# A change to a kernel

A Trainium2 kernel in raw Bass. Each change is traced through the code before it is run; then its result is given, and at the end why.

## The inputs

From the reference program:

~~~python
kernel_name = 'mk_adaln_ffn_d4_seqx_r4_0440f0'
~~~

The reference program's inputs, by name, type and shape:

~~~text
x: float32 [64, 64, 256]
itok_B_0_7: int32 [64]
condB_zX: float32 [64]
condB_zY: float32 [64]
condB_zR: float32 [64]
itok_B_0_30: int32 [64]
L0_cond_weight: float32 [8, 256, 256]
L0_cond_bias: float32 [8, 256]
L0_ffn_cn_w1: float32 [256, 256]
L0_ffn_cn_b1: float32 [256]
L0_ffn_cn_w2: float32 [256, 128]
L0_ffn_cn_b2: float32 [128]
L0_ffn_cn_w3: float32 [128, 64]
L0_ffn_cn_b3: float32 [64]
L0_ffn_cn_w4: float32 [64, 1]
L0_ffn_cn_b4: float32 [1]
L0_ffn_gc_w1: float32 [256, 128]
L0_ffn_gc_b1: float32 [128]
L0_ffn_gc_w2: float32 [128, 64]
L0_ffn_gc_b2: float32 [64]
L0_ffn_gc_w3: float32 [64, 1]
L0_ffn_gc_b3: float32 [1]
L0_ffn_adaptive_range: float32 [1]
L1_ffn_W_in: float32 [256, 1024]
L1_ffn_b_in: float32 [1024]
L1_ffn_W_out: float32 [1024, 256]
L1_ffn_b_out: float32 [256]
L2_cond_W: float32 [32, 256, 256]
L2_cond_b: float32 [32, 256]
L2_ffn_w1: float32 [256, 1024]
L2_ffn_b1: float32 [1024]
L2_ffn_w2: float32 [1024, 256]
L2_ffn_b2: float32 [256]
L3_cond_W1: float32 [256, 1024]
L3_cond_b1: float32 [1024]
L3_cond_W2: float32 [1024, 192]
L3_cond_b2: float32 [192]
L3_cond_We: float32 [8, 1024, 64]
L3_cond_be: float32 [8, 64]
L3_ffn_router_w: float32 [256, 8]
L3_ffn_router_b: float32 [8]
L3_ffn_sw1: float32 [256, 512]
L3_ffn_sb1: float32 [512]
L3_ffn_sw2: float32 [512, 256]
L3_ffn_sb2: float32 [256]
L3_ffn_rw1: float32 [8, 256, 512]
L3_ffn_rb1: float32 [8, 512]
L3_ffn_rw2: float32 [8, 512, 256]
L3_ffn_rb2: float32 [8, 256]
~~~

## The kernel

This version passes the check below. Parts that the changes do not touch are left out, as marked.

~~~python
import concourse.bass as bass
from concourse import mybir
ALU = mybir.AluOpType
ACT = mybir.ActivationFunctionType
F32 = mybir.dt.float32
F32R = mybir.dt.float32r
BF16 = mybir.dt.bfloat16
I32 = mybir.dt.int32
U32 = mybir.dt.uint32
AX = mybir.AxisListType
ds, ts = bass.ds, bass.ts
class Names(dict):
# ... lines 13 to 15 left out
BATCH, SEQ, D = 64, 64, 256
# ... lines 17 to 19 left out
NC = T // CH
BPC = CH // SEQ
# ... lines 22 to 28 left out
def segments(eng, cuts, body):
    for lo, hi in zip(cuts, cuts[1:]):
        if hi - lo == 1:
            body(lo, lo)
        else:
            with eng.Fori(lo, hi) as step:
                body(step, lo)
# ... lines 36 to 39 left out
def per_batch(ap, n=BPC):
# ... lines 41 to 68 left out
    m.base = (nc.sbuf_base + 31) // 32 * 32
# ... lines 70 to 94 left out
def prepare(nc, m, d, sem):
# ... lines 96 to 119 left out
    with nc.psum_tensor("prep_psum", [P, 5, 512], F32) as ps:
# ... lines 121 to 167 left out
        with nc.Block() as block:
# ... lines 169 to 179 left out
            def _(dve):
# ... lines 181 to 208 left out
                for name in ("cnw1", "cnw2", "cnw3", "cnw4"):
                    nc.vector.tensor_tensor(m[name + "L"][:], stage[name][:],
                                            m[name + "H"][:].bitcast(F32), ALU.subtract)
# ... lines 212 to 226 left out
def layer0(nc, m, d, sem):
# ... lines 228 to 253 left out
    with nc.psum_tensor("l0_tok", [P, CH], F32) as ps_tok, nc.psum_tensor("l0_turn", [P, CH], F32) as ps_turn, \
# ... lines 255 to 267 left out
        def _(pe):
            def pair(c, rep, q):
# ... lines 270 to 273 left out
                for b in (c * BPC + 2 * q, c * BPC + 2 * q + 1):
# ... lines 275 to 286 left out
            def body(j, rep):
# ... lines 288 to 307 left out
                if rep < NC + 2:
                    if rep >= 1:
                        pe.wait_ge(sem.g_act, j)
                    if rep < NC:
                        pe.wait_ge(sem.sums, j + 1)
                        for k in range(KD):
                            last = nc.tensor.matmul(ps_g[:, 0:BPC], gcw1[:, k], gsum[:, j % 2, ts(k, BPC)], start=k == 0, stop=k == KD - 1)
# ... lines 315 to 358 left out
            segments(pe, CUTS, body)
        @block.scalar
        def _(act):
# ... lines 362 to 366 left out
            def body(j, rep):
# ... lines 368 to 382 left out
                if rep < NC + 2:
# ... lines 384 to 390 left out
                    if rep < NC:
                        last = nc.scalar.activation(g1, ps_g[:, 0:BPC], ACT.Gelu, bias=bias(m, "gc_b1"), scale=1.0 / SEQ)
# ... lines 393 to 426 left out
            segments(act, CUTS, body)
        @block.vector
        def _(dve):
            def cond(c, rep):
                if rep >= 2:
                    dve.wait_ge(sem.g_mm, c - 1)
                for h in range(KD):
                    dve.wait_ge(sem.turn_mm, KD * c + h + 1)
                    nc.vector.tensor_tensor(by_batch(m.Y[:, h, ds(c * CH, CH)]), by_batch(ps_turn[:]),
                                            per_batch(m.cond0[:, ds(h * BATCH + c * BPC, BPC)]), ALU.add)\
# ... lines 437 to 440 left out
                for h in range(KD):
                    last = nc.vector.tensor_reduce(gsum[:, c % 2, ts(h, BPC)], by_batch(m.Y[:, h, ds(c * CH, CH)]), AX.X, ALU.add)
                last.then_inc(sem.sums, 1)
            def body(j, rep):
                upd = within(rep - 4, 0, NITEM)
                u = j - 4
                if rep < NITEM:
                    for h in range(KD):
# ... lines 449 to 451 left out
                        nc.vector.tensor_tensor(m.h1L[:, j % 2, h], m.h1F[:, h], m.h1H[:, j % 2, h].bitcast(F32),
                                                ALU.subtract).then_inc(sem.h1_low, 1)
                if upd:
# ... lines 455 to 460 left out
                    nc.vector.scalar_tensor_tensor(by_batch(m.cs[:]), by_batch(m.th[:]), sc(m, m.AMUL),
                                                   per_batch(m.coupl_b[:, ds(uc * BPC, BPC)]), ALU.mult, ALU.add)\
# ... lines 463 to 465 left out
                if within(rep - 1, 0, NITEM):
# ... lines 467 to 470 left out
                    nc.vector.tensor_tensor(m.h2L[:, i % 2], m.h2F[:], m.h2H[:, i % 2].bitcast(F32), ALU.subtract)\
                      .then_inc(sem.h2_low, 1)
                if within(rep - 2, 0, NITEM):
# ... lines 474 to 477 left out
                    nc.vector.tensor_tensor(m.h3L[:, i % 2], m.h3F[:], m.h3H[:, i % 2].bitcast(F32), ALU.subtract)\
                      .then_inc(sem.h3_low, 1)
                if within(rep - 2, 0, NC):
                    i = j - 2
                    dve.wait_ge(sem.g_act, j + 1)
                    nc.vector.tensor_scalar(m.coupl_b[:, ds(i * BPC, BPC)], tg, sc(m, m.GMUL), sc(m, m.TENTH),
# ... lines 484 to 486 left out
                if upd:
# ... lines 488 to 491 left out
                    nc.vector.tensor_tensor(m.Y[:, 1, ds(uc * CH, CH)], m.Y[:, 1, ds(uc * CH, CH)], m.t1[:], ALU.subtract)\
# ... lines 493 to 500 left out
            segments(dve, CUTS, body)
        @block.gpsimd
        def _(pool):
            def low(c, done, made, at):
                for h in range(KD):
                    pool.wait_ge(made, 2 * at + h + 1)
                    pool.tensor_tensor(m.YL[:, h, ds(c * CH, CH)], m.Y[:, h, ds(c * CH, CH)],
                                       m.YH[:, h, ds(c * CH, CH)].bitcast(F32), ALU.subtract).then_inc(done, 1)
            def body(j, rep):
                upd = within(rep - 4, 0, NITEM)
                u = j - 4
                if upd:
                    uc = u % NC
                    pool.wait_ge(sem.cs_done, u + 1)
                    if rep - 4 >= 1:
                        pool.wait_ge(sem.y_upd, 2 * u)
                    pool.tensor_tensor(m.t1[:], m.cs[:], m.Y[:, 0, ds(uc * CH, CH)], ALU.mult).then_inc(sem.t1_done, 1)
                if rep + 2 < NC:
                    low(j + 2, sem.yl_cond, sem.yh_cond, j + 2)
                if upd and rep - 4 < LAST_SPLIT:
                    low(uc, sem.yl_upd, sem.yh_upd, u)
            low(0, sem.yl_cond, sem.yh_cond, 0)
            low(1, sem.yl_cond, sem.yh_cond, 1)
            segments(pool, CUTS, body)
FF1 = 1024
KF1 = FF1 // P
def layer1(nc, m, d, sem):
# ... lines 528 to 609 left out
    with nc.psum_tensor("l1_lap", [P, 2, CH], F32) as ps_lap, nc.psum_tensor("l1_u", [P, 2, CH], F32) as ps_u, \
            nc.psum_tensor("l1_wt", [P, 2, 1024], BF16) as ps_w, nc.Block() as block:
        @block.tensor
        def _(pe):
            def body(c, rep):
                pe.wait_ge(sem.x1_sum, 2 * c + 2)
                for h in range(KD):
                    if rep >= 1:
                        pe.wait_ge(sem.du_a, 2 * c - 1 + h)
                    for k in range(KD):
                        nc.tensor.matmul(ps_lap[:, h], m.lap[:, k, ts(h, P)], m.X[:, k, ds(c * CH, CH)],
                                         start=k == 0, stop=k == KD - 1)
                    x = by_batch(m.X[:, h, ds(c * CH, CH)])
                    u = by_batch(ps_u[:, h])
                    nc.tensor.matmul(u[:, :, 1:64], m.ident[:], x[:, :, 0:63], start=True, stop=False)
                    nc.tensor.matmul(u[:, :, 1:63], m.ident[:], x[:, :, 2:64], start=False, stop=False)
                    nc.tensor.matmul(u[:, :, 0:1], m.ident[:], x[:, :, 1:2], start=False, stop=False)
                    nc.tensor.matmul(u[:, :, 0:64:63], m.ident[:], x[:, :, 1:63:61], start=False, stop=True)\
                      .then_inc(sem.lap_mm, 1)
# ... lines 629 to 637 left out
            segments(pe, [1, NC], body)
# ... lines 639 to 657 left out
        def _(dve):
# ... lines 659 to 676 left out
            def body(c, rep):
                if rep + 1 < NC:
                    add(c + 1, rep + 1)
                for h in range(KD):
                    i = 2 * c + h
                    dve.wait_ge(sem.lap_mm, i + 1)
                    nc.vector.tensor_tensor(by_batch(m.ub[:, h]), by_batch(ps_u[:, h]), per_batch(zY[:, ds(c * BPC, BPC)]), ALU.mult)
                    nc.vector.tensor_tensor(by_batch(m.ab[:, h]), by_batch(ps_lap[:, h]), per_batch(zX[:, ds(c * BPC, BPC)]), ALU.mult)\
# ... lines 685 to 707 left out
            segments(dve, [2, NC - 1, NC], body)
            dve.wait_ge(sem.w1_dve, 6)
        @block.gpsimd
        def _(pool):
            def body(c, rep):
                for h in range(KD):
                    i = 2 * c + h
                    x = by_batch(m.X[:, h, ds(c * CH, CH)])
                    pool.wait_ge(sem.x1_sum, i + 1)
                    pool.tensor_tensor(by_batch(m.cb[:, h]), x, per_batch(zR[:, ds(c * BPC, BPC)]), ALU.mult).then_inc(sem.du_c, 1)
                    pool.wait_ge(sem.du_c, 2 * i + 1)
                    at = apart(pool, c * BPC)
                    pool.tensor_tensor(by_batch(m.cb[:, h]), per_batch(m.zk[:, ds(at, BPC)]), by_batch(m.cb[:, h]),
                                       ALU.subtract).then_inc(sem.du_c, 1)
                    if rep >= 1:
                        pool.wait_ge(sem.du_done, i - 1)
                    pool.wait_ge(sem.du_c, 2 * i + 2)
                    at = apart(pool, c * CH)
                    pool.tensor_tensor(m.db[:, h], m.cb[:, h], m.X[:, h, ds(at, CH)], ALU.mult).then_inc(sem.du_d, 1)
            segments(pool, range(NC + 1), body)
    with nc.psum_tensor("l1_red", [P, CH], F32) as ps, nc.Block() as block:
        reduce_part(block, ps, m.mx1[:], SX, ISX, 1)
    with nc.psum_tensor("l1_h", [P, 4, CH], F32) as ps_h, nc.Block() as block:
        @block.tensor
        def _(pe):
            def body(c, rep):
                pe.wait_ge(sem.q_done, 2 * c + 2)
                for j in range(KF1):
                    t = c * KF1 + j
                    if rep >= 1 or j >= 4:
                        pe.wait_ge(sem.hid_act, t - 3)
                    for k in range(KD):
                        for n, q in enumerate((m.qH, m.qL)):
                            last = nc.tensor.matmul(ps_h[:, j % 4], m.w_in[:, k, ts(j, P)], q[:, c % 2, k],
                                                    start=k == 0 and n == 0, stop=k == KD - 1 and n == 1)
                    last.then_inc(sem.hid_mm, 1)
            segments(pe, [0, 1, NC], body)
        @block.scalar
        def _(act):
            def body(c, rep):
                for j in range(KF1):
                    t = c * KF1 + j
                    act.wait_ge(sem.hid_mm, t + 1)
                    t = apart(act, t)
                    nc.scalar.activation(m.hid[:, t], ps_h[:, j % 4], ACT.Gelu, bias=bias(m, "b_in", j),
                                         scale=s1[:, DEQ][:, j:j + 1]).then_inc(sem.hid_act, 1)
            segments(act, [0, NC], body)
        @block.vector
        def _(dve):
            def quantize(c, rep):
                for h in range(KD):
# ... lines 759 to 766 left out
                    nc.vector.tensor_scalar(m.qH[:, c % 2, h], t, MAGIC, None, ALU.subtract).then_inc(sem.q_dve, 1)
                    dve.wait_ge(sem.q_dve, 3 * i + 3)
                    nc.vector.scalar_tensor_tensor(m.qL[:, c % 2, h], t, MAGIC, m.qH[:, c % 2, h], ALU.subtract, ALU.subtract)\
                      .then_inc(sem.q_done, 1)
            def body(c, rep):
                if rep + 1 < NC:
                    quantize(c + 1, rep + 1)
                for j in range(KF1):
                    t = c * KF1 + j
                    dve.wait_ge(sem.hid_act, t + 1)
                    t = apart(dve, t)
                    nc.vector.tensor_reduce(m.mx2[:, ds(t, 1)], m.hid[:, t], AX.X, ALU.max, apply_absolute_value=True)\
                      .then_inc(sem.hid_max, 1)
            quantize(0, 0)
            segments(dve, [0, 1, NC - 1, NC], body)
# ... lines 782 to 784 left out
    with nc.psum_tensor("l1_o", [P, 2, KD, CH], F32) as ps_o, nc.Block() as block:
        AHEAD = 3
        @block.scalar
        def _(act):
# ... lines 789 to 798 left out
            def body(c, rep):
                for k in range(KF1):
                    t = c * KF1 + k
                    if rep < NC - 1 or k + AHEAD < KF1:
                        magic(t + AHEAD)
                    act.wait_ge(sem.g_scaled, t + 1)
                    t = apart(act, t)
                    nc.scalar.activation(m.gH[:, k % GS], m.hid[:, t], ACT.Identity).then_inc(sem.g_high, 1)
                    if rep >= 1 and k == 2:
                        result(c - 1, rep - 1)
            for t in range(AHEAD):
                magic(t)
            segments(act, range(NC + 1), body)
            result(NC - 1, NC - 1)
        def low(eng, t, k, used, done):
# ... lines 814 to 817 left out
            eng.tensor_tensor(m.gL[:, k % GS], m.hid[:, t], m.gH[:, k % GS].bitcast(F32), ALU.subtract).then_inc(done, 1)
        @block.gpsimd
        def _(pool):
# ... lines 821 to 826 left out
            def body(c, rep):
                for k in range(1, KF1, 2):
                    low(pool, c * KF1 + k, k, rep >= 1 or k >= GS, sem.g_low_odd)
                    if rep >= 1 and k == 3:
                        result(c - 1, rep - 1)
            segments(pool, [0, 1, NC], body)
            result(NC - 1, NC - 1)
        @block.vector
        def _(dve):
# ... lines 836 to 839 left out
            def body(c, rep):
                for k in range(KF1):
                    t = c * KF1 + k
                    if rep < NC - 1 or k < KF1 - 1:
                        clip(t + 1)
                    dve.wait_ge(sem.g_clip, t + 1)
                    if rep >= 1 or k >= GS:
                        dve.wait_ge(sem.g_mm1, t - GS + 1)
                    nc.vector.tensor_scalar(m.hid[:, t], m.hid[:, t], MAGIC, s1[:, WOUT_A][:, k:k + 1], ALU.subtract, ALU.mult)\
                      .then_inc(sem.g_scaled, 1)
                    if k % 2 == 1:
                        low(dve, t - 1, k - 1, rep >= 1 or k - 1 >= GS, sem.g_low)
            clip(0)
            segments(dve, [0, 1, NC - 1, NC], body)
        @block.tensor
        def _(pe):
            def body(c, rep):
                if rep >= 2:
                    pe.wait_ge(sem.o1_act, 2 * c - 2)
                for k in range(KF1):
                    t = c * KF1 + k
                    pe.wait_ge((sem.g_low, sem.g_low_odd)[k % 2], c * (KF1 // 2) + k // 2 + 1)
                    for h in range(KD):
                        for n, g in enumerate((m.gH, m.gL)):
                            last = nc.tensor.matmul(ps_o[:, c % 2, h], m.w_out[:, k, ts(h, P)], g[:, k % GS],
                                                    start=k == 0 and n == 0, stop=k == KF1 - 1 and n == 1)
                    last.then_inc(sem.g_mm1, 1)
            segments(pe, [0, 1, 2, NC], body)
def split_weights(nc, m, sem, loads, loaded, high, low):
    with nc.Block() as block:
# ... lines 870 to 875 left out
        def _(dve):
# ... lines 877 to 879 left out
            for n, (stage, _, hi, lo) in enumerate(loads):
                dve.wait_ge(high, n + 1)
                nc.vector.tensor_tensor(lo[:], stage, hi[:].bitcast(F32), ALU.subtract).then_inc(low, 1)
            dve.wait_ge(low, len(loads))
def layer2(nc, m, d, sem):
# ... lines 885 to 889 left out
    place(nc, m, "cw2", [P, BPC, KD, D], F32, W + 68 * KB)
# ... lines 891 to 904 left out
    with nc.psum_tensor("l2_tok", [P, CH], F32) as ps_tok, nc.psum_tensor("l2_turn", [P, CH], F32) as ps_turn, \
# ... lines 906 to 908 left out
        def _(sp):
            def body(c, rep):
                for b in range(BPC):
                    i = sp.value_load(m.ids2[0:1, ds(c * BPC + b, 1)], min_val=0, max_val=31)
                    if rep >= 1:
                        sp.wait_ge(sem.tok2_mm, (c - 1) * PAIRS + b // 2 + 1)
                    i = apart(sp, i)
                    sp.dma_start(m.cw2[:, b], d.c2_w[ds(i, 1)].rearrange("e (k p) o -> p (e k) o", p=P))\
                      .then_inc(sem.cw2_loaded[b], 16)
            segments(sp, [0, 1, NC], body)
        @block.tensor
        def _(pe):
# ... lines 921 to 938 left out
            def body(c, rep):
                pe.wait_ge(sem.y2_low, 2 * c + 2)
                for j in range(KF1):
                    if rep >= 1 or j >= 4:
                        pe.wait_ge(sem.h2a_act, c * KF1 + j - 3)
                    for k in range(KD):
                        last = products(nc, ps_h[:, j % 4], [w[:, k, ts(j, P)] for w in w1],
                                        [y[:, c % 2, k] for y in (m.y2H, m.y2L)], k == 0, k == KD - 1)
                    last.then_inc(sem.h2a_mm, 1)
                if rep + 1 < NC:
                    cond(c + 1, rep + 1)
                if rep >= 1:
                    pe.wait_ge(sem.x3_sum, 2 * c)
                for k in range(KF1):
                    pe.wait_ge(sem.h2a_low, c * KF1 + k + 1)
                    for h in range(KD):
                        last = products(nc, ps_o[:, h], [w[:, k, ts(h, P)] for w in w2],
                                        (m.h2H_[:, k], m.h2L_[:, k]), k == 0, k == KF1 - 1)
                    last.then_inc(sem.o2_mm, 1)
            cond(0, 0)
            segments(pe, [0, 1, NC - 1, NC], body)
        @block.scalar
        def _(act):
# ... lines 962 to 967 left out
            def body(c, rep):
                for j in range(KF1):
                    act.wait_ge(sem.h2a_mm, c * KF1 + j + 1)
                    if rep >= 1:
                        act.wait_ge(sem.o2_mm, (c - 1) * KF1 + j + 1)
                    if rep >= 1 or j >= 4:
                        act.wait_ge(sem.h2a_low, c * KF1 + j - 3)
                    nc.scalar.activation(m.h2H_[:, j], ps_h[:, j % 4], ACT.Relu, bias=bias(m, "f2_b1", j))
                    nc.scalar.activation(m.h2F_[:, j % 4], ps_h[:, j % 4], ACT.Relu, bias=bias(m, "f2_b1", j))\
                      .then_inc(sem.h2a_act, 1)
                if rep + 1 < NC:
                    cond(c + 1, rep + 1)
            cond(0, 0)
            segments(act, [0, 1, NC - 1, NC], body)
        @block.vector
        def _(dve):
# ... lines 984 to 988 left out
            def cond(c, rep):
                for h in range(KD):
# ... lines 991 to 996 left out
                    nc.vector.tensor_tensor(by_batch(m.y2F[:, h]), by_batch(ps_turn[:]),
                                            per_batch(m.cond2[:, ds(h * BATCH + c * BPC, BPC)]), ALU.add)\
# ... lines 999 to 1002 left out
                for h in range(KD):
                    dve.wait_ge(sem.y2_high, 2 * c + h + 1)
                    nc.vector.tensor_tensor(m.y2L[:, c % 2, h], m.y2F[:, h], m.y2H[:, c % 2, h].bitcast(F32), ALU.subtract)\
# ... lines 1006 to 1012 left out
            def body(c, rep):
                if rep + 1 < NC:
                    copy_x(c + 1, rep + 1)
                if rep >= 1:
                    result(c - 1, rep - 1)
                for j in range(KF1):
                    dve.wait_ge(sem.h2a_act, c * KF1 + j + 1)
                    nc.vector.tensor_tensor(m.h2L_[:, j], m.h2F_[:, j % 4], m.h2H_[:, j].bitcast(F32), ALU.subtract)\
                      .then_inc(sem.h2a_low, 1)
                if rep + 1 < NC:
                    cond(c + 1, rep + 1)
            copy_x(0, 0)
            cond(0, 0)
            segments(dve, [0, 1, NC - 1, NC], body)
# ... lines 1027 to 1031 left out
PART = 64
# ... lines 1033 to 1036 left out
def layer3_shared(nc, m, d, sem, z_rows):
    W = m.work
    for name, shape, at in (("c3w1H", [KD, FF1], 0), ("c3w1L", [KD, FF1], 8), ("w2H", [2, KF1, D], 16),
                            ("w2L", [2, KF1, D], 32),
# ... lines 1041 to 1045 left out
    place(nc, m, "we", [P, 2, KF1, PART], F32, W + 48 * KB)
# ... lines 1047 to 1071 left out
    w1, w2, sw1, sw2 = (m.c3w1H, m.c3w1L), (m.w2H, m.w2L), (m.sw1H, m.sw1L), (m.sw2H, m.sw2L)
    SHARED = D - PART
    split_weights(nc, m, sem, ((m.st3a[:], d.c3_w1.rearrange("(k p) n -> p k n", p=P), *w1),
                               (m.st3b[:], d.c3_w2.rearrange("(k p) n -> p k n", p=P), *[w[:, 0, :, 0:SHARED] for w in w2]),
                               (m.st3b[:], None, *[w[:, 1, :, 0:SHARED] for w in w2]),
# ... lines 1077 to 1080 left out
    STEPS, RANKS_READ = 25, 20
    with nc.psum_tensor("l3_h", [P, 4, CH], F32) as ps_h, nc.psum_tensor("l3_o", [P, KD, CH], F32) as ps_o, \
# ... lines 1083 to 1085 left out
        def _(sp):
            sp.dma_start(m.rw[:], d.rw.rearrange("(k p) n -> p k n", p=P)).then_inc(sem.r_loaded, 16)
            sp.dma_start(m.rb[:], d.rb.partition_broadcast(P)).then_inc(sem.r_loaded, 16)
            def body(c, rep):
                for b in range(BPC):
                    i = sp.value_load(m.ids0[0:1, ds(c * BPC + b, 1)], min_val=0, max_val=7)
                    if rep >= 1 or b >= 2:
                        sp.wait_ge(sem.we_low, c * BPC + b - 1)
                    i = apart(sp, i)
                    sp.dma_start(m.we[:, b % 2], d.we[ds(i, 1)].rearrange("e (k p) o -> p (e k) o", p=P))\
                      .then_inc(sem.we_loaded[b % 2], 16)
            segments(sp, [0, 1, NC], body)
        @block.tensor
        def _(pe):
            def body(c, rep):
# ... lines 1101 to 1104 left out
                        if j < 4:
                            if rep == 1:
                                pe.wait_ge(sem.h3a_act, KF1)
                            elif rep >= 2 and j < 2:
                                pe.wait_ge(sem.x4_sum, 2 * (c - 1))
                            elif rep >= 2:
                                pe.wait_ge(sem.sh_act, KS * (c - 1))
                        else:
                            pe.wait_ge(sem.h3a_act, c * KF1 + j - 3)
                        for k in range(KD):
                            last = products(nc, ps_h[:, j % 4], [w[:, k, ts(j, P)] for w in w1],
                                            [x[:, c % 2, k] for x in (m.x3H, m.x3L)], k == 0, k == KD - 1)
                        last.then_inc(sem.h3a_mm, 1)
                if shared:
                    pe.wait_ge(sem.z_low, 2 * c)
                    if not main:
                        pe.wait_ge(sem.x4_sum, 2 * (NC - 1))
                        pe.wait_ge(sem.sh_act, KS * (NC - 1))
                    for j in range(KS):
                        if main:
                            pe.wait_ge(sem.h3a_act, c * KF1 + j + 5)
                        for k in range(KD):
                            last = products(nc, ps_h[:, j], [w[:, k, ts(j, P)] for w in sw1],
                                            (m.zH[:, k], m.zL[:, k]), k == 0, k == KD - 1)
# ... lines 1129 to 1134 stand in the diff
                            last = nc.tensor.matmul(ps_e[:, 0, ts(q, NE)], m.zF[:, k, ts(q, P)], m.rw[:, k],
                                                    start=k == 0, stop=k == KD - 1)
                    last.then_inc(sem.r_mm, 1)
                    for g in range(2):
                        for q in range(2):
                            for h in range(KD):
                                last = nc.tensor.transpose(ps_o[:, g, ts(q * KD + h, P)], m.zF[:, h, ts(2 * g + q, P)], m.ident[:])
# ... lines 1142 to 1148 stand in the diff
                    nc.tensor.matmul(ps_e[:, 1, 0:32], m.before[:], m.hsum[:].rearrange("p q e -> p (q e)"), start=True, stop=True)
                    nc.tensor.matmul(ps_e[:, 1, 32:64], m.ones1[:], m.hsum[:].rearrange("p q e -> p (q e)"), start=True, stop=True)\
                      .then_inc(sem.rank_mm, 1)
                    second(c, main, 0)
                if main:
                    if not shared:
                        pe.wait_ge(sem.ye_act, 1)
                    turn(c, 0)
                    if shared:
                        pe.wait_ge(sem.rt_step, (c - 1) * STEPS + RANKS_READ)
                    batches(c, rep, 1)
                    batches(c, rep, 2)
                    turn(c, 1)
                    batches(c, rep, 3)
                    turn(c, 2)
                if shared:
                    second(c, main, 1)
                if main:
                    if not shared:
                        pe.wait_ge(sem.ye_act, PAIRS)
                    turn(c, 3)
            def batches(c, rep, q):
                if q >= 2:
                    pe.wait_ge(sem.ye_act, c * PAIRS + q - 1)
                for b in (2 * q, 2 * q + 1):
                    if b % 2 == 1 and q >= 2:
                        pe.wait_ge(sem.ye_act, c * PAIRS + q)
                    pe.wait_ge(sem.we_low, c * BPC + b + 1)
                    for k in range(KF1):
                        if b == 0:
                            pe.wait_ge(sem.h3a_low, c * KF1 + k + 1)
                        last = products(nc, ps_e[0:SEQ, q % 2, ts(b % 2, D)], [h[:, k, ts(b, SEQ)] for h in (m.h3aH, m.h3aL)],
                                        [w[:, b % 2, k] for w in w2], k == 0, k == KF1 - 1)
                    last.then_inc(sem.e_mm, 1)
            def second(c, main, h):
                for k in range(KS):
                    pe.wait_ge(sem.sh_low, KS * (c - 1) + k + 1)
                    if main and k == KS - 1:
                        if h == 0:
                            pe.wait_ge(sem.zt_act, 2 * c)
# ... lines 1189 to 1191 left out
                last.then_inc(sem.s2_mm, 1)
            def turn(c, q):
# ... lines 1194 to 1196 left out
                last.then_inc(sem.t3_mm, 1)
            segments(pe, CUTS, body)
        @block.scalar
        def _(act):
            def body(c, rep):
                main, shared = rep < NC, rep >= 1
                if main:
                    for j in range(KF1):
                        act.wait_ge(sem.h3a_mm, c * KF1 + j + 1)
                        if rep >= 1:
                            act.wait_ge(sem.e_mm, c * BPC)
                        if j >= 4:
                            act.wait_ge(sem.h3a_low, c * KF1 + j - 3)
                        elif rep >= 2:
                            act.wait_ge(sem.sh_low, KS * (c - 1))
                        elif rep == 1:
                            act.wait_ge(sem.h3a_low, KF1)
# ... lines 1214 to 1216 left out
                if shared:
                    for j in range(KS):
                        act.wait_ge(sem.sh_mm, KS * (c - 1) + j + 1)
                        if rep >= 2:
                            act.wait_ge(sem.s2_mm, 2 * (c - 1))
                        if main:
                            act.wait_ge(sem.h3a_low, c * KF1 + j + 5)
                        else:
                            act.wait_ge(sem.sh_low, KS * (NC - 1))
                        nc.scalar.activation(m.shH[:, j], ps_h[:, j], ACT.Gelu, bias=bias(m, "sb1", j))
                        nc.scalar.activation(m.h3aF[:, j], ps_h[:, j], ACT.Gelu, bias=bias(m, "sb1", j))\
                          .then_inc(sem.sh_act, 1)
                    for g in range(2):
                        act.wait_ge(sem.zt_mm, 2 * (c - 1) + g + 1)
                        if rep >= 2:
                            act.wait_ge(sem.scattered, 128 * (c - 1))
                        nc.scalar.copy(m.zt[:, 2 * g:2 * g + 2].rearrange("p q n -> p (q n)"), ps_o[:, g]).then_inc(sem.zt_act, 1)
                if main:
                    for q in range(PAIRS):
                        act.wait_ge(sem.e_mm, c * BPC + 2 * q + 2)
                        if rep >= 1 or q >= 2:
                            act.wait_ge(sem.t3_mm, c * PAIRS + q - 1)
                        nc.scalar.copy(m.ye[:, q % 2].rearrange("p b n -> p (b n)"), ps_e[0:SEQ, q % 2]).then_inc(sem.ye_act, 1)
            segments(act, CUTS, body)
        @block.vector
        def _(dve):
            def split_x(c, rep):
                if rep >= 2:
                    dve.wait_ge(sem.h3a_mm, (c - 1) * KF1)
                for h in range(KD):
                    nc.vector.tensor_copy(m.x3H[:, c % 2, h], m.X[:, h, ds(c * CH, CH)]).then_inc(sem.x3_high, 1)
                for h in range(KD):
# ... lines 1249 to 1259 stand in the diff
                    if rep + 1 < NC:
                        split_x(c + 1, rep + 1)
                    for j in range(KF1):
                        dve.wait_ge(sem.h3a_act, c * KF1 + j + 1)
# ... lines 1264 to 1270 stand in the diff
                        nc.vector.tensor_tensor(m.shL[:, j], m.h3aF[:, j], m.shH[:, j].bitcast(F32), ALU.subtract)\
# ... lines 1272 to 1285 stand in the diff
                    dve.wait_ge(sem.t3_mm, PAIRS * (c + 1))
                    nc.vector.tensor_scalar(m.zF[:, 0], ps_o[:, 0], bias(m, "c3_b2"), None, ALU.add).then_inc(sem.z_done, 1)
                    nc.vector.tensor_tensor(by_batch(m.zF[:, 1]), by_batch(ps_o[:, 1]), per_batch(m.cond3[:, ds(c * BPC, BPC)]),
                                            ALU.add).then_inc(sem.z_done, 1)
                    for h in range(KD):
                        dve.wait_ge(sem.z_done, 2 * c + h + 1)
                        nc.vector.tensor_copy(m.zH[:, h], m.zF[:, h]).then_inc(sem.z_high, 1)
                    for h in range(KD):
                        dve.wait_ge(sem.z_high, 2 * c + h + 1)
                        nc.vector.tensor_tensor(m.zL[:, h], m.zF[:, h], m.zH[:, h].bitcast(F32), ALU.subtract)\
                          .then_inc(sem.z_low, 1)
            n = [0]
            def step(c, i):
                i.then_inc(sem.rt_step, 1)
                n[0] += 1
                dve.wait_ge(sem.rt_step, c * STEPS + n[0])
            def route_a(c, rep):
                n[0] = 0
                rank = m.rank8[:].unsqueeze(1).broadcast_to([P, PAIRS, NE])
                biggest = m.rmax[:].broadcast_to([P, PAIRS, NE])
                def first_of_max(hot, x):
                    step(c, nc.vector.tensor_reduce(m.rmax[:], x[:], AX.X, ALU.max))
                    step(c, nc.vector.tensor_tensor(m.rtmp[:], x[:], biggest, ALU.is_equal))
                    step(c, nc.vector.tensor_tensor(m.rtmp[:], m.rtmp[:], rank, ALU.mult))
# ... lines 1310 to 1317 left out
                nc.vector.tensor_tensor(m.hsum[:], m.hac[:], m.hbc[:], ALU.add).then_inc(sem.hot_done, 1)
# ... lines 1319 to 1322 left out
            def route_b(c, rep):
                at = c * PAIRS
                dve.wait_ge(sem.rank_mm, c + 1)
# ... lines 1326 to 1332 left out
                if rep >= 1:
                    dve.wait_ge(sem.scattered, 128 * c)
                step(c, nc.vector.tensor_copy(m.posc[:], m.posf[:]))
                nc.vector.tensor_copy(m.pos[:, ds(at, PAIRS)], m.posc[:]).then_inc(sem.pos_done, 1)
                assert n[0] == STEPS, n[0]
            def result(c, h):
                dve.wait_ge(sem.s2_mm, 2 * c + h + 1)
                x = m.X[:, h, ds(c * CH, CH)]
                nc.vector.scalar_tensor_tensor(x, ps_h[:, h], bias(m, "sb2", h), x, ALU.add, ALU.add).then_inc(sem.x4_sum, 1)
            dve.wait_ge(sem.iota_done, 2)
            nc.vector.tensor_copy(m.rank8[:], m.rank8i[:]).then_inc(sem.rank_const, 1)
            nc.vector.tensor_copy(m.free_row[:], m.base_i[:]).then_inc(sem.rank_const, 1)
            dve.wait_ge(sem.r_loaded, 32)
            split_x(0, 0)
            dve.wait_ge(sem.rank_const, 2)
            segments(dve, CUTS, body)
            dve.wait_ge(sem.x4_sum, 2 * NC)
        @block.gpsimd
        def _(pool):
            pool.iota(m.rank8i[:], pattern=[[-1, NE]], base=NE, channel_multiplier=0).then_inc(sem.iota_done, 1)
            pool.iota(m.base_i[:], pattern=[[REGION, NE]], base=0, channel_multiplier=0).then_inc(sem.iota_done, 1)
            pool.memset(m.before[:], 1.0).then_inc(sem.before_done, 1)
            pool.wait_ge(sem.before_done, 1)
            pool.affine_select(out=m.before[:], in_=m.before[:], compare_op=ALU.is_gt, fill=0.0, base=0,
                               pattern=[[1, P]], channel_multiplier=-1).then_inc(sem.before_done, 1)
            def scatter(c):
                pool.wait_ge(sem.pos_done, c + 1)
                pool.wait_ge(sem.zt_act, 2 * (c + 1))
                for q in range(PAIRS):
# ... lines 1362 to 1376 stand in the diff
    for half, src, k in ((0, d.ew1, KD), (1, d.ew2, KS)):
        i = 2 * e + half
        if i >= 1:
            pool.wait_ge(sem.ew_low, i)
        pool.dma_start(m.ew[:].rearrange("p (k n) -> p k n", k=k), src[e].rearrange("(k p) n -> p k n", p=P))\
            .then_inc(sem.ew_loaded, 16)
        hi, lo = (t[:, e, ts(half, N1)] for t in (m.ewH, m.ewL))
        pool.wait_ge(sem.ew_loaded, 16 * (i + 1))
        pool.tensor_copy(hi, m.ew[:]).then_inc(sem.ew_high, 1)
        pool.wait_ge(sem.ew_high, i + 1)
        pool.tensor_tensor(lo, m.ew[:], hi.bitcast(F32), ALU.subtract).then_inc(sem.ew_low, 1)
def layer3_tables(nc, m, d, sem, z_rows):
    W = m.work
    at = W + 136 * KB
    for name, shape, dt in (("prob", [TT_, NE], F32), ("rt2", [TT_, NE], F32), ("rt", [TT_, 1], F32), ("lanef", [1], F32),
                            ("lanei", [1], I32), ("tiles", [NE], F32), ("upto", [NE], F32), ("gap", [NE], F32), ("base_f", [NE], F32),
                            ("past", [NE], F32), ("sum1", [1], F32), ("shift", [NE], F32), ("posw", [TT_, 2], F32), ("tab", [2], F32), ("lane32", [1], F32), ("tabf", [2 * P], F32),
                            ("b1raw", [HS], F32), ("b2raw", [D], F32), ("b1all", [HS], F32R), ("b2all", [D], F32R)):
        place(nc, m, name, [P] + shape, dt, at)
        at += max(32, 4 * shape[0] * (shape[1] if len(shape) > 1 else 1))
    assert at <= W + 150 * KB
    place(nc, m, "zeros", [P, D], F32, W + 150 * KB)
    place(nc, m, "b1t", [40, HS], F32R, W + 155 * KB)
    place(nc, m, "sel", [40, 4, P], F32R, W + 157 * KB)
# ... lines 1401 to 1409 left out
    with nc.psum_tensor("l3_tab", [P, CH], F32) as ps, nc.Block() as block:
# ... lines 1411 to 1430 left out
        def _(dve):
# ... lines 1432 to 1437 left out
            step(nc.vector.tensor_tensor(m.prob[:], m.logits[:], wide(m.rt), ALU.subtract))
            step(nc.vector.tensor_copy(m.base_f[:], m.base_i[:]))
            step(nc.vector.tensor_tensor(m.tiles[:], m.free_row[:], m.base_f[:], ALU.subtract))
            step(nc.vector.tensor_scalar(m.tiles[:], m.tiles[:], 1.0 / P, 0.5 - 0.5 / P, ALU.mult, ALU.add))
            step(nc.vector.tensor_scalar(m.tiles[:], m.tiles[:], MAGIC, None, ALU.add))
            step(nc.vector.tensor_scalar(m.tiles[:], m.tiles[:], MAGIC, None, ALU.subtract))
# ... lines 1444 to 1461 left out
            step(nc.vector.tensor_scalar(m.lane32[32:64, :], m.lanef[32:64, :], 32.0, None, ALU.subtract))
# ... lines 1463 to 1471 left out
            step(nc.vector.tensor_tensor(m.shift[:], m.upto[:], m.tiles[:], ALU.subtract))
            step(nc.vector.scalar_tensor_tensor(m.shift[:], m.shift[:], float(P), m.base_f[:], ALU.mult, ALU.subtract))
# ... lines 1474 to 1480 left out
            for raw, all_, t in ((m.b1raw, m.b1all, m.b1t), (m.b2raw, m.b2all, m.b2t)):
                step(nc.vector.tensor_copy(all_[0:40, :], raw[0:40, :]))
                step(nc.vector.tensor_copy(t[:], raw[0:40, :]))
                step(nc.vector.tensor_tensor(t[32:40, :], raw[32:40, :], all_[32:40, :].bitcast(F32), ALU.subtract))
# ... lines 1485 to 1498 left out
def layer3_experts(nc, m, d, sem, z_rows, e_rows):
# ... lines 1500 to 1508 left out
    def steps(eng, body):
        segments(eng, FOURS, lambda s, rep: [body(4 * s + u, 4 * rep + u, s) for u in range(4)])
    with nc.psum_tensor("ex_z", [P, CH], F32) as ps_z, nc.psum_tensor("ex_h", [P, 2, CH], F32) as ps_h, \
# ... lines 1512 to 1514 left out
        def _(sp):
# ... lines 1516 to 1521 left out
            segments(sp, [0, 1, NSLOT // 4], lambda s, rep: [rows(4 * s + u, 4 * rep + u) for u in range(4)])
# ... lines 1523 to 1563 left out
            def body(t, rep, turn):
                if rep + 1 < NSLOT:
                    turn_in(t + 1, rep + 1, turn + (rep % 4 + 1) // 4)
                if rep < NSLOT:
                    first(t, rep)
                if within(rep - 1, 0, NSLOT):
                    turn_hidden(t - 1, rep - 1)
                if within(rep - 2, 0, NSLOT):
                    second(t - 2, rep - 2)
# ... lines 1573 to 1580 left out
            def body(t, rep, turn):
                if rep < NSLOT:
                    act.wait_ge(sem.eh_mm, t + 1)
                    if rep >= 2:
                        act.wait_ge(sem.ex_mm, t - 1)
                    nc.scalar.activation(m.ehF[:, rep % 2], ps_h[:, rep % 2], ACT.Gelu).then_inc(sem.eh_act, 1)
                if within(rep - 1, 0, NSLOT):
                    i = t - 1
                    act.wait_ge(sem.ex_mm, i + 1)
                    if rep - 1 >= 2:
                        act.wait_ge(sem.eo_mm, i - 1)
                    nc.scalar.copy(m.exH[:, (rep - 1) % 2].rearrange("p k n -> p (k n)"), ps_x[:, (rep - 1) % 2]).then_inc(sem.ex_high, 1)
                if within(rep - 3, 0, NSLOT):
                    store(t - 3, rep - 3)
# ... lines 1595 to 1598 left out
        def _(dve):
            def turned(t, rep):
# ... lines 1601 to 1609 left out
                nc.vector.tensor_tensor(m.zxL[:, rep % 2].rearrange("p k n -> p (k n)"), ps_z[:, 0:D],
                                        m.zxH[:, rep % 2].rearrange("p k n -> p (k n)").bitcast(F32), ALU.subtract)\
                  .then_inc(sem.zx_low, 1)
            def body(t, rep, turn):
                if rep + 1 < NSLOT:
                    turned(t + 1, rep + 1)
                if within(rep - 1, 0, NSLOT):
                    i, r = t - 1, (rep - 1) % 2
                    dve.wait_ge(sem.ex_high, i + 1)
                    nc.vector.tensor_tensor(m.exL[:, r].rearrange("p k n -> p (k n)"), ps_x[:, r],
                                            m.exH[:, r].rearrange("p k n -> p (k n)").bitcast(F32), ALU.subtract)\
                      .then_inc(sem.ex_low, 1)
                if within(rep - 2, 0, NSLOT):
                    i, r = t - 2, (rep - 2) % 2
                    dve.wait_ge(sem.eo_mm, i + 1)
                    if rep - 2 >= 2:
                        dve.wait_ge(sem.eo_stored[r], 16 * (2 * turn + (rep % 4 - 2) // 2))
                    nc.vector.tensor_copy(m.eo[:, r], ps_o[:, r, 0:D]).then_inc(sem.eo_out, 1)
            turned(0, 0)
            steps(dve, body)
def layer3_combine(nc, m, d, sem, e_rows, out):
# ... lines 1631 to 1635 left out
    def steps(eng, body):
        segments(eng, [0, 1, TT_ // 4], lambda s, rep: [body(4 * s + u, 4 * rep + u, s) for u in range(4)])
# ... lines 1638 to 1648 left out
            def body(t, rep, turn):
                if rep >= 4:
                    act.wait_ge(sem.co_mm, t - 3)
                t = apart(act, t)
                nc.scalar.copy(m.xc[:, rep % 4], m.X[:, :, ds(t * P, P)]).then_inc(sem.co_copy, 1)
# ... lines 1654 to 1656 left out
            def body(t, rep, turn):
                pe.wait_ge(sem.co_copy, t + 1)
                if rep >= 4:
                    pe.wait_ge(sem.co_sum, 2 * (t - 3))
                for h in range(KD):
                    last = nc.tensor.transpose(ps[:, rep % 4, ts(h, P)], m.xc[:, rep % 4, h], m.ident[:])
                last.then_inc(sem.co_mm, 1)
# ... lines 1664 to 1666 left out
            def body(t, rep, turn):
                u = rep % 4
                if rep >= 4:
                    dve.wait_ge(sem.co_stored[u], 16 * turn)
                dve.wait_ge(sem.gathered[u], 32 * (turn + 1))
                dve.wait_ge(sem.co_mm, t + 1)
                c = apart(dve, t)
                nc.vector.scalar_tensor_tensor(m.res[:, u], m.ra[:, u], m.pw[:, ds(c, 1), 0:1].rearrange("p a b -> p (a b)"),
                                               ps[:, u, 0:D], ALU.mult, ALU.add).then_inc(sem.co_sum, 1)
                dve.wait_ge(sem.co_sum, 2 * t + 1)
                c = apart(dve, t)
                nc.vector.scalar_tensor_tensor(m.res[:, u], m.rbb[:, u], m.pw[:, ds(c, 1), 1:2].rearrange("p a b -> p (a b)"),
                                               m.res[:, u], ALU.mult, ALU.add).then_inc(sem.co_sum, 1)
            steps(dve, body)
        @block.sync
        def _(sp):
            def body(t, rep, turn):
                sp.wait_ge(sem.co_sum, 2 * t + 2)
                t = apart(sp, t)
                sp.dma_start(out[ds(t * P, P), :], m.res[:, rep % 4]).then_inc(sem.co_stored[rep % 4], 16)
            steps(sp, body)
            for u in range(4):
                sp.wait_ge(sem.co_stored[u], 16 * (TT_ // 4))
L0_SEMS = """rows_clear prep_pool prep_load prep_pe prep_hot prep_dve tok_mm tok_act turn_mm y_added yh_cond yl_cond yh_upd
yl_upd h1_act h1_mm h1_low h2_act h2_mm h2_low h3_act h3_mm h3_low th_act th_mm sums g_act g_mm coupl_b
cs_done t0_done t1_done y_upd""".split()
L1_SEMS = """x1_sum lap l1_const w1_loaded w1_rec w1_dve w1_scale w1_clip win_m wout_m win_q wout_q win_mm win_t lap_mm
du_a du_b du_c du_d du_done du_max q_done q_dve hid_mm hid_act hid_max g_round g_clip g_low_odd g_scaled
g_high g_low g_mm1 o1_act x2_sum""".split()
# ... lines 1696 to 1702 stand in the diff
INPUTS = {
    "xT": "x", "ids0": "itok_B_0_7", "ids2": "itok_B_0_30", "zX": "condB_zX", "zY": "condB_zY", "zR": "condB_zR",
    "c0_wT": "L0_cond_weight", "c0_b": "L0_cond_bias",
    "cn_w1": "L0_ffn_cn_w1", "cn_b1": "L0_ffn_cn_b1", "cn_w2": "L0_ffn_cn_w2", "cn_b2": "L0_ffn_cn_b2",
    "cn_w3": "L0_ffn_cn_w3", "cn_b3": "L0_ffn_cn_b3", "cn_w4": "L0_ffn_cn_w4", "cn_b4": "L0_ffn_cn_b4",
    "gc_w1": "L0_ffn_gc_w1", "gc_b1": "L0_ffn_gc_b1", "gc_w2": "L0_ffn_gc_w2", "gc_b2": "L0_ffn_gc_b2",
    "gc_w3": "L0_ffn_gc_w3", "gc_b3": "L0_ffn_gc_b3", "ar": "L0_ffn_adaptive_range",
    "w_inT": "L1_ffn_W_in", "b_in": "L1_ffn_b_in", "w_out": "L1_ffn_W_out", "b_out": "L1_ffn_b_out",
    "c2_w": "L2_cond_W", "c2_b": "L2_cond_b", "f2_w1": "L2_ffn_w1", "f2_b1": "L2_ffn_b1",
    "f2_w2": "L2_ffn_w2", "f2_b2": "L2_ffn_b2", "c3_w1": "L3_cond_W1", "c3_b1": "L3_cond_b1",
    "c3_w2": "L3_cond_W2", "c3_b2": "L3_cond_b2", "we": "L3_cond_We", "be": "L3_cond_be",
    "rw": "L3_ffn_router_w", "rb": "L3_ffn_router_b", "sw1": "L3_ffn_sw1", "sb1": "L3_ffn_sb1",
    "sw2": "L3_ffn_sw2", "sb2": "L3_ffn_sb2", "ew1": "L3_ffn_rw1", "eb1": "L3_ffn_rb1",
    "ew2": "L3_ffn_rw2", "eb2": "L3_ffn_rb2",
}
def acquire(nc, sem, names, groups=()):
    for name in names:
        sem[name] = nc.alloc_semaphore(name)
    for name, n in groups:
        sem[name] = [nc.alloc_semaphore(f"{name}{i}") for i in range(n)]
def retire(nc, sem):
    for s in list(sem.values()):
        nc.clear_and_free_semaphores(s if isinstance(s, list) else [s])
    sem.clear()
    nc.all_engine_barrier()
def build(nc, d, out):
    sem, m = Names(), Names()
# ... lines 1730 to 1737 left out
    acquire(nc, sem, L2_SEMS, (("cw2_loaded", BPC),))
# ... lines 1739 to 1769 left out
~~~

## The check

Each version is built for the chip and then run in the instruction-level simulator with its race detector on. The run must end, and the outputs must be finite and agree with the reference within bounds. A version can fail by a data race, a semaphore race, a deadlock, NaN or inf, wrong values, a read of memory that it has not written, or a refusal by the build. The simulator fills memory that was never written with NaN and refuses most reads of bytes that still belong to an earlier tile.

## Change 1, to the kernel above

~~~diff
--- before.py
+++ after.py
@@ -1129,6 +1129,7 @@
                         last.then_inc(sem.sh_mm, 1)
                     if rep == 1:
                         pe.wait_ge(sem.r_loaded, 32)
+                        pe.wait_ge(sem.before_done, 2)
                     pe.wait_ge(sem.ye_act, PAIRS * c)
                     for q in range(PAIRS):
                         for k in range(KD):
@@ -1142,7 +1143,7 @@
                         last.then_inc(sem.zt_mm, 1)
                 if main:
                     if rep >= 1:
-                        pe.wait_ge(sem.hot_done, c)
+                        pe.wait_ge(sem.rt_step, (c - 1) * STEPS + 1)
                     batches(c, rep, 0)
                 if shared:
                     pe.wait_ge(sem.hot_done, c)
@@ -1249,11 +1250,14 @@
                     dve.wait_ge(sem.x3_high, 2 * c + h + 1)
                     nc.vector.tensor_tensor(m.x3L[:, c % 2, h], m.X[:, h, ds(c * CH, CH)],
                                             m.x3H[:, c % 2, h].bitcast(F32), ALU.subtract).then_inc(sem.x3_low, 1)
-            def high_we(c, rep, b):
+            def split_we(c, rep, b):
                 dve.wait_ge(sem.we_loaded[b % 2], 16 * (4 * c + b // 2 + 1))
                 if rep >= 1 or b >= 2:
                     dve.wait_ge(sem.e_mm, c * BPC + b - 1)
                 nc.vector.tensor_copy(m.w2H[:, b % 2, :, SHARED:D], m.we[:, b % 2]).then_inc(sem.we_high, 1)
+                dve.wait_ge(sem.we_high, c * BPC + b + 1)
+                nc.vector.tensor_tensor(m.w2L[:, b % 2, :, SHARED:D], m.we[:, b % 2], m.w2H[:, b % 2, :, SHARED:D].bitcast(F32),
+                                        ALU.subtract).then_inc(sem.we_low, 1)
             def body(c, rep):
                 main, shared = rep < NC, rep >= 1
                 if main:
@@ -1264,7 +1268,7 @@
                         nc.vector.tensor_tensor(m.h3aL[:, j], m.h3aF[:, j % 4], m.h3aH[:, j].bitcast(F32), ALU.subtract)\
                           .then_inc(sem.h3a_low, 1)
                         if j < 2:
-                            high_we(c, rep, j)
+                            split_we(c, rep, j)
                 if shared:
                     for j in range(KS):
                         dve.wait_ge(sem.sh_act, KS * (c - 1) + j + 1)
@@ -1272,14 +1276,14 @@
                           .then_inc(sem.sh_low, 1)
                     route_a(c - 1, rep - 1)
                 if main:
-                    high_we(c, rep, 2)
-                    high_we(c, rep, 3)
+                    split_we(c, rep, 2)
+                    split_we(c, rep, 3)
                 if shared:
                     route_b(c - 1, rep - 1)
                     result(c - 1, 0)
                 if main:
                     for b in range(4, BPC):
-                        high_we(c, rep, b)
+                        split_we(c, rep, b)
                 if shared:
                     result(c - 1, 1)
                 if main:
@@ -1362,15 +1366,8 @@
                     for k in range(2):
                         pool.indirect_dma_start(z_rows, bass.IndirectOffsetOnAxis(ap=m.posc[:, q, k:k + 1], axis=0),
                                                 m.zt[:, q], None).then_inc(sem.scattered, 16)
-            def body(c, rep):
-                for b in range(BPC):
-                    if rep >= 1 and b == 6:
-                        scatter(c - 1)
-                    pool.wait_ge(sem.we_high, c * BPC + b + 1)
-                    pool.tensor_tensor(m.w2L[:, b % 2, :, SHARED:D], m.we[:, b % 2], m.w2H[:, b % 2, :, SHARED:D].bitcast(F32), ALU.subtract)\
-                      .then_inc(sem.we_low, 1)
-            segments(pool, range(NC + 1), body)
-            scatter(NC - 1)
+            for c in range(NC):
+                scatter(c)
             pool.wait_ge(sem.scattered, 128 * NC)
 N1, NW = KD * HS, KD * HS + KS * D
 def expert_weights(nc, pool, m, d, sem, e):
@@ -1696,7 +1693,7 @@
 L2_SEMS = """w2_loaded w2_high w2_low xs_copied tok2_mm tok2_act turn2_mm y2_added y2_high y2_low h2a_mm h2a_act h2a_low
 o2_mm x3_sum""".split()
 L3_SEMS = """w3_loaded w3_high w3_low r_loaded we_low x3_low h3a_act x4_sum sh_act h3a_mm z_low sh_mm ye_act r_mm z_done
-h3a_low o3_mm zt_act hot_done rank_mm rt_step e_mm sh_low s2_mm zt_mm t3_mm scattered ye_clear x3_high we_high
+h3a_low zt_act hot_done rank_mm rt_step e_mm sh_low s2_mm zt_mm t3_mm scattered x3_high we_high
 z_high pos_done iota_done rank_const before_done ew_low ew_loaded ew_high zeros_done tab_pool rt_dve rt_exp
 tab_done tab_mm eb_loaded padded zx_mm zx_low eh_act eh_mm ex_low ex_mm eo_out eo_mm ex_high zx_high
 co_sum co_mm co_copy""".split()
~~~

### Trace

1. Hunks in order.
 - PE, rep 1: adds a wait `before_done >= 2`.
 - PE, main: the gate on `batches(c, rep, 0)` goes from `hot_done >= c` to `rt_step >= (c-1)*STEPS+1`. It guards `ps_e`.
 - DVE: `high_we` becomes `split_we`, which adds a wait on `we_high` and the subtract into `w2L[:, b%2, :, SHARED:D]`, raising `we_low`. Three hunks rename the calls at b = 0, 1, then 2, 3, then 4 to 7.
 - Pool: the `w2L` loop goes, leaving `scatter(c)` for c = 0..7.
 - `L3_SEMS`: `o3_mm` and `ye_clear` go.

2. Size facts. T = 64*64 = 4096. `by_batch` pieces and `[P, CH]` fp32 PSUM tiles of one bank give CH = 512, so BPC = 8, NC = 8 and PAIRS = 4 (`scattered` rises 4*2*16 = 128 per chunk, which agrees with `128 * c`).

3. Is the new subtract legal on DVE? Its operands are `m.we` (F32), `w2H` bitcast to F32 and output `w2L`, all SBUF, all 128 partitions starting at 0. Two SBUF inputs in the same quadrant are no hang case. `split_weights` on DVE already has the same form, `tensor_tensor(lo[:], stage, hi[:].bitcast(F32), ALU.subtract)`. It is legal.

4. Does the subtract read `w2H` before the copy lands? The Trainium skill's VectorE page says a same-engine read after write is not safe without a semaphore. The code has `dve.wait_ge(sem.we_high, c * BPC + b + 1)`. The copies run b = 0..7 for each c, so copy number c*8+b+1 is the one just issued: 1 for c=0,b=0; 20 for c=2,b=3; 64 for c=7,b=7. The wait names exactly that copy.

5. Can `w2L` be overwritten while PE reads the batch that used the slot before? Slot b%2 was last used by batch c*8+b-2, whose `e_mm` count is c*8+b-1. The kept wait is `e_mm >= c*BPC+b-1`, before both writes. For c=0, b<2 there is no earlier user in the loop. In the other direction PE waits `we_low >= c*BPC+b+1` before reading either half, and that increment now follows the copy's completed wait. Both directions are ordered.

6. Can SP reload `we` too early? SP waits `we_low >= c*8+b-1` before loading slot b%2, which is the subtract of batch b-2; its copy was waited for before it. The DMA side is read through `we_loaded[b%2] >= 16*(4c+b//2+1)`: c=1,b=0 gives 80, the fifth load of slot 0. Only one load per slot is in flight, because the next waits for the consumer. No gap.

7. Does moving work to DVE close a cycle? Trip c=0 first. DVE does j=0 then `split_we(0)`, j=1 then `split_we(1)`, then j=2..7. These need only `h3a_act` and the first two loads. `split_we(2)` needs `e_mm >= 1`: PE reaches `batches(0,0,0)` after its h3a products, needing `h3a_low` up to 8 and `we_low` 1 and 2, all raised earlier on DVE. `split_we(3)` needs `e_mm >= 2`, from the same call. b=4 and b=5 need `e_mm` 3 and 4 from `batches(1)`, fed by `we_low` 3 and 4. b=6 and b=7 need 5 and 6, from `batches(2)`, which also needs `ye_act` 1 and 2 from ACT. It advances.

8. Middle trip c=3. DVE's `split_we(0)` and `(1)` need `e_mm` 23 and 24, from PE's previous trip. Then comes `route_a(2)`, needing PE's router products, which PE issues before `batches(c, rep, 0)`. Then `split_we(2)` needs `e_mm >= 25`. PE's gate for that batch is now `rt_step >= 2*25+1 = 51`, the first step of `route_a(2)`, ahead of `split_we(2)` on DVE. Next PE waits `hot_done >= 3`, raised by the last printed instruction of `route_a(2)`, also ahead. `split_we(3)` needs 26, from `batches(0)`.

9. Continuing c=3: `route_b(2)` needs `rank_mm >= 3`, which PE issues after `batches(0)` without needing more `we_low`. PE's `batches(1)` needs `rt_step >= 2*25+20 = 70`, in `route_b(2)`, and `we_low` 27 and 28, before it on DVE. `result(2,0)` needs `s2_mm >= 5`, from `second(3, main, 0)`, which needs `zt_act >= 6`. ACT's zt copies need `scattered >= 256`: scatters 0 and 1. Scatter 1 follows `pos_done >= 2`, raised in DVE's trip 2. Then b=4..7 proceed as in trip 0, and `result(2,1)` needs `second(.., 1)`, reached after `batches(3)`, whose `we_low` 32 precedes it on DVE. No cycle.

10. Last trip rep = 8: `main` is false, so no `split_we` and no batches. `route_a(7)`, `hot_done` 8, `rank_mm` 8, `route_b(7)` and `pos_done` 8 follow, and Pool's `scatter(7)` needs `zt_act >= 16`, reached. Pool ends with `scattered >= 1024`.

11. Is the earlier gate enough for `ps_e`? Router logits sit in `ps_e[:, 0, ...]`, and `batches(c, rep, 0)` overwrites bank 0 with `start`. Any two engines on one bank and quadrant collide, so every DVE read of the logits must lie at or before step 1 of `route_a(c-1)`. Its body lines 1310 to 1317 are left out. The printed `first_of_max(hot, x)` works on an SBUF-style `x[:]`, and `m.logits` is kept for the tables, which fits a first step that moves logits plus `rb` into SBUF; the deciding line is not visible. `step` increments on that instruction's completion, and only DVE raises `rt_step`, in order, so value 51 means that one instruction ended.

12. Bank 1: `rank_mm` writes `ps_e[:, 1, 0:64]`. The wait `hot_done >= c` still stands before it for `hsum`, and `ye_act >= PAIRS*c` covers ACT's earlier reads. Running `batches(0)` sooner touches bank 0 only. Bank 1 is released to `batches(1)` by RANKS_READ, unchanged.

13. What did Pool's removed loop order implicitly? `m.before` is written by Pool and read by PE in the rank matmul; PE's wait on Pool's `we_low` used to follow it. Now `before_done >= 2` at rep 1 names the `affine_select`, and later trips follow on the same engine. The iotas are waited by `iota_done >= 2` on DVE. `posc` is protected by `scattered >= 128*c` in `route_b` and by `pos_done`; `zt` by `zt_act` and `scattered`. Nothing stays uncovered.

14. Dropped names `o3_mm` and `ye_clear`: no printed line uses either. `we_high` and `we_low` remain. `segments(pool, range(NC+1), ...)` was already fully unrolled, so the plain loop keeps integer c.

15. Weighing: no cycle, no unordered slot, no missing operand. The riskiest new access is PE's early write of `ps_e` bank 0, closed by `pe.wait_ge(sem.rt_step, (c - 1) * STEPS + 1)` provided the first step is the sole logits read. The forecast is a pass, with that unseen line as the remaining risk.

Verdict before the run: it passes the check (chance of passing: 86 in 100).

### Result

The version passed the check.

## Why change 1 passed

A near version failed with a data race:

~~~text
RaceCondition: Single-core race (core 0)
READ(before_6986) without proper synchronization with prior op WRITE(before_6986) which is Pool instruction #194, but this READ is only synchronized with Pool instructions through #192.
Prior Instruction I-10027 :  PL TensorScalarAffineSelect wait:S[before_done]>=1 out=[dt.float32@before_6986_set:[[128, 128], [1, 128]]] in=[R[Pool_zero], dt.float32@before_6986_set:[[128, 128], [1, 128]]] base=0 pattern=[[1, 128]] channel_multiplier=-1 compare_op=AluOpType.is_gt fill_value=nan  update:S[before_done]++1
[cut]
~~~

From that version to this one:

~~~diff
--- before.py
+++ after.py
@@ -1130,4 +1130,5 @@
                     if rep == 1:
                         pe.wait_ge(sem.r_loaded, 32)
+                        pe.wait_ge(sem.before_done, 2)
                     pe.wait_ge(sem.ye_act, PAIRS * c)
                     for q in range(PAIRS):
~~~

The easiest break was PE's first rank matmul, which reads `m.before`. Pool writes it once, by `memset` and then `affine_select`, each raising `before_done`.

In the earlier kernel PE reached that read after waiting on `we_low`, which Pool raised from `w2L` subtracts issued after the `affine_select`. That wait ordered the table as a side effect. The change moves the subtract to DVE, so `we_low` no longer says anything about Pool's later start-up work.

The new `pe.wait_ge(sem.before_done, 2)` restores the order: 2 is reached when the `affine_select` completes. It stands at `rep == 1`, ahead of the first rank matmul, and later trips follow it in PE's program order.

The near version differs by that one line. Its message names a read of `before` against Pool's `TensorScalarAffineSelect`, #194, with the reader synchronized through #192. The printed order (two `iota`, `memset`, `affine_select`) makes #192 likely the second `iota`, reached through DVE's `iota_done` wait. The reader is likely the rank matmul, the one printed use of `m.before` outside Pool.

The deciding rule, from the message: a read must be synchronized with the instruction that wrote the bytes. The Trainium skill likewise says that engines synchronize through semaphores. No chip run is shown.

The trace in hindsight. The forecast was right. Step 13 decided it: it found that PE's wait on Pool's `we_low` used to cover `m.before`, and that `before_done >= 2` now does.

One false count, in step 1: "Three hunks rename the calls". Two do: one for b = 0 and 1, one for 2, 3 and 4 to 7. Nothing later depends on it.

Recounted and right: 51 and 70 for `rt_step`, 23 to 25 for `e_mm`, 80 for `we_loaded`, 1024 for `scattered`.

Step 11 rested on left-out lines: that the first step of `route_a` is the last read of the logits in `ps_e`. The pass settles that doubt for the simulator. Step 2 inferred CH from tile shapes, since its definition is left out.

To carry over. When a change moves work off an engine, list what the consumers' old waits on that engine also ordered, one-time constants included, and check that the write of each such constant is still ordered before its first read.
